# A change to a kernel

A Trainium2 kernel in raw Bass. Each change is traced through the code before it is run; then its result is given, and at the end why.

## The inputs

From the reference program:

~~~python
kernel_name = 'mk_gnn_resnorm_d2_gnn_r8_a955d6'
~~~

The reference program's inputs, by name, type and shape:

~~~text
x: float32 [1250, 768]
src: int32 [20000]
dst: int32 [20000]
L0_gnn_W1: float32 [768, 768]
L0_gnn_a_src1: float32 [8, 96]
L0_gnn_a_dst1: float32 [8, 96]
L0_gnn_b1: float32 [768]
L0_gnn_W2: float32 [768, 768]
L0_gnn_a_src2: float32 [1, 768]
L0_gnn_a_dst2: float32 [1, 768]
L0_gnn_b2: float32 [768]
L1_gnn_W1: float32 [768, 2048]
L1_gnn_a1_src: float32 [4, 512]
L1_gnn_a1_dst: float32 [4, 512]
L1_gnn_b1: float32 [2048]
L1_gnn_W2: float32 [2048, 768]
L1_gnn_a2_src: float32 [1, 768]
L1_gnn_a2_dst: float32 [1, 768]
L1_gnn_b2: float32 [768]
~~~

## The kernel

This version passes the check below. Parts that the changes do not touch are left out, as marked.

~~~python
from contextlib import ExitStack
import concourse.bass as bass
from concourse import mybir
from concourse.alu_op_type import AluOpType as ALU
ACT = mybir.ActivationFunctionType
AX = mybir.AxisListType
F32 = mybir.dt.float32
F16 = mybir.dt.float16
BF16 = mybir.dt.bfloat16
I32 = mybir.dt.int32
U16 = mybir.dt.uint16
BIG = 1e30
SLOPE = 0.2
W_SCALE = 64.0
def gnn_kernel(nc, x, src, dst, w1_0, as1_0, ad1_0, b1_0, w2_0, as2_0, ad2_0, b2_0,
               w1_1, as1_1, ad1_1, b1_1, w2_1, as2_1, ad2_1, b2_1, out):
    N, F = x.shape
    E = src.shape[0]
    P = 125
    T = N // P
    KF = F // 128
    HA, CA = as1_0.shape
    HB, CB = as1_1.shape
    KB = HB * CB // 128
    CC = CB // 128
    FH = F // 2
    PIECES = [(0, 500), (500, 375), (875, 375)]
    HALVES = [(0, FH + 1), (FH + 1, FH)]
    G0, G1, G2, GH = HA, HA + 1, HA + 1 + HB, HA + HB + 2
# ... lines 30 to 38 left out
    x1 = nc.dram_tensor("x1", (N, F), F32, kind="Internal").ap()
    x1t = nc.dram_tensor("x1t", (T, 128, 2 * KF * P), F16, kind="Internal").ap()
    with ExitStack() as ctx:
        def sb(name, shape, dt):
            return ctx.enter_context(nc.sbuf_tensor(name, shape, dt))
        def sem(name):
            return ctx.enter_context(nc.semaphore(name))
        PS = ctx.enter_context(nc.psum_tensor("PS", [128, 8, 512], F32))
        counts = sb("counts", [128, T, N], U16)
        nomask = sb("nomask", [128, T, N], BF16)
        hreg = sb("hreg", [128, T * 8 * 128], F32)
        areg = sb("areg", [128, T * N], F32)
        ring = sb("ring", [128, 4, N], F32)
        p_b = sb("p_b", [128, 2, N], F32)
        wbuf = sb("wbuf", [128, KF * 2 * CB], F16)
        stage = sb("stage", [128, 2, 512], F32)
        arow1 = sb("arow1", [128, 2, CB], F32)
        xt = sb("xt", [128, 2, 2, KF, P], F16)
        zb = sb("zb", [128, N], F32)
        hl_out = sb("hl_out", [128, 2, N], F16)
        ident = sb("ident", [128, 128], F32)
        no_ident = sb("no_ident", [128, P], BF16)
        al_src = sb("al_src", [128, GH, T], F32)
        al_dst = sb("al_dst", [128, GH, T], F32)
        mx = sb("mx", [128, T], F32)
        pcol = sb("pcol", [128, 2, T], F32)
# ... lines 65 to 73 left out
        eps_c = sb("eps_c", [128, 4], F32)
        stats = sb("stats", [128, 2, 6], F32)
        aggr = sb("aggr", [128, 2], F32)
# ... lines 77 to 90 stand in the diff
        assert (at + N + 500) // 2 <= T * N - N
        edges = p_b[:, 0, 0:512].bitcast(I32).rearrange("p (a b e) -> p a b e", a=2, b=2)
        edges_f = p_b[:, 0, 512:1024].rearrange("p (a e) -> p a e", a=4)
# ... lines 94 to 102 left out
        span = ring[0:T, 0, 1030:1032].bitcast(I32)
# ... lines 104 to 106 left out
        hh = h16[:, 0:4 * T * CB].rearrange("p (b l t c) -> p b l t c", b=2, l=2, t=T)
        a32 = areg[:, :].rearrange("p (t n) -> p t n", t=T)
        ahl = a16[:, 0:2 * T * N].rearrange("p (l t n) -> p l t n", l=2, t=T)
        w1a = a16[:, 0:KF * 2 * F].rearrange("p (k l n) -> p k l n", k=KF, l=2)
        w2a = a16[:, 0:HA * 2 * F].rearrange("p (k l n) -> p k l n", k=HA, l=2)
        w2b = a16[:, 0:KB * 2 * F].rearrange("p (k l n) -> p k l n", k=KB, l=2)
        w1b = wbuf[:, :].rearrange("p (k l n) -> p k l n", k=KF, l=2)
        wf = wbuf[:, :].bitcast(F32)
        arow = wf[:, 0:2 * F].rearrange("p (a n) -> p a n", a=2)
        xin = wf[:, 0:2 * F].rearrange("p (a n) -> p a n", a=2)
        b2_b = wf[:, 2 * F:3 * F]
        as_0 = wf[:, 2 * F:2 * F + N]
# ... lines 119 to 128 left out
        junk_lin = zb[:, :].bitcast(BF16)[:, 0:2 * F].rearrange("p (a n) -> p a n", a=2)
        junk_head = hl_out[:, 1, 0:2 * CB].bitcast(BF16).rearrange("p (a n) -> p a n", a=2)
# ... lines 131 to 138 left out
        oh_free = sem("oh_free")
# ... lines 140 to 142 left out
        cb_ready = sem("cb_ready")
        cb_free = sem("cb_free")
# ... lines 145 to 148 left out
        xt_lo = sem("xt_lo")
# ... lines 150 to 153 left out
        ws_stored = [sem(f"ws_stored{i}") for i in range(2)]
        w2_in = sem("w2_in")
# ... lines 156 to 161 stand in the diff
        lin_used_a = sem("lin_used_a")
        lin_used_v = sem("lin_used_v")
# ... lines 164 to 169 left out
        m_done = sem("m_done")
        mt_done = sem("mt_done")
        mt_used = sem("mt_used")
# ... lines 173 to 205 left out
        sum_done = sem("sum_done")
        ones_done = sem("ones_done")
        block = ctx.enter_context(nc.Block())
        D0, D1, D2, D3 = 0, T, 2 * T, 2 * T + HB * T
        HL = {G0: 0, **{G1 + k: 1 + k for k in range(HB)}, G2: HB + 1}
        NW0 = KF * 2
        JOBS = [(CA, FH, w2_0[k * CA:(k + 1) * CA, i * FH:(i + 1) * FH], w2a_s[:, k, :, i * FH:(i + 1) * FH])
                for k in range(HA) for i in range(2)]
        N_W2A = len(JOBS)
        JOBS += [(128, CB, w1_1[j * 128:(j + 1) * 128, k * CB:(k + 1) * CB], w1b_s[k, :, j])
                 for k in range(HB) for j in range(KF)]
# ... lines 217 to 225 left out
        def pieces():
            return enumerate(PIECES)
        @block.gpsimd
# ... lines 229 to 235 stand in the diff
                nc.gpsimd.memset(eps_c[:, i:i + 1], value).then_inc(s_const, 1)
            nc.gpsimd.iota(node_iota, [[1, N]], base=0, channel_multiplier=0,
                           allow_small_or_imprecise_dtypes=True).then_inc(s_const, 1)
            nc.gpsimd.iota(pair_row[:, 0, :], [[1, STEPS_MAX], [0, GRP]], base=1, channel_multiplier=0,
                           allow_small_or_imprecise_dtypes=True).then_inc(s_const, 1)
            nc.gpsimd.iota(pair_row[:, 1, :], [[-1, STEPS_MAX], [0, GRP]], base=1000, channel_multiplier=0,
# ... lines 242 to 245 left out
            nc.gpsimd.affine_select(out=ident[:], in_=ident[:], compare_op=ALU.not_equal, fill=1.0,
# ... lines 247 to 255 left out
            def low_piece(n):
                pool.wait_ge(w_hi, n + 1)
                if n < NW0:
                    rows, w, hi, lo = 128, FH, *[w1a[:, n // 2, l, n % 2 * FH:(n % 2 + 1) * FH] for l in range(2)]
                else:
                    m = n - NW0
                    rows, w, _, to = JOBS[m]
                    hi, lo = [wsp[0:rows, m % 2, l, 0:w] for l in range(2)]
                    if m >= 2:
                        pool.wait_ge(ws_stored[m % 2], 16 * (m // 2))
                nc.gpsimd.tensor_tensor(lo, stage[0:rows, n % 2, 0:w], hi, ALU.subtract).then_inc(w_lo, 1)
                if n >= NW0:
                    pool.wait_ge(w_lo, n + 1)
                    pool.dma_start(to, wsp[0:rows, m % 2, :, 0:w]).then_inc(ws_stored[m % 2], 16)
                if n + 2 < NW0 + len(JOBS):
                    load_piece(n + 2)
            def split_io(jobs):
# ... lines 273 to 280 stand in the diff
            load_piece(1)
            pool.dma_start(xin0[0:P, 0, :], x[0:P, :]).then_inc(x_in[0], 16)
# ... lines 283 to 289 stand in the diff
                pool.wait_ge(xt_ready, t - 1)
                pool.dma_start(xin0[0:P, t % 2, :], x[t * P:(t + 1) * P, :]).then_inc(x_in[t % 2], 16)
# ... lines 292 to 298 stand in the diff
            pool.dma_start(w2a[0:CA], w2a_s).then_inc(w2_in, 16)
            pool.wait_ge(h1_stored, 32 * HA)
            for t in range(T):
                if t >= 2:
                    pool.wait_ge(lin_done, D1 + t - 1)
                else:
                    pool.wait_ge(ul_done, HA)
                pool.dma_start(h1t_a[t % 2], h1s_0[t]).then_inc(h1t_in[t % 2], 16)
# ... lines 307 to 313 stand in the diff
                    pool.wait_ge(x_in_used, t - 1)
                pool.dma_start(xin[0:P, t % 2, :], x[t * P:(t + 1) * P, :]).then_inc(x_in[t % 2], 16)
                if t >= 1:
                    split_io(LATE[T + t - 1])
# ... lines 318 to 324 stand in the diff
                pool.dma_start(arow1[:, 1, :], ad1_1[k].partition_broadcast(128)).then_inc(arow_in, 16)
                if k == 0:
                    for i in range(2):
                        pool.wait_ge(ws_stored[i], 8 * len(JOBS))
                else:
                    pool.wait_ge(lin_done, D2 + k * T)
# ... lines 331 to 333 left out
            for k in range(HB):
                head_inputs(k)
                for t in range(T):
                    n = k * T + t
                    if n >= 2:
# ... lines 339 to 345 stand in the diff
            for t in range(T):
                if t >= 2:
                    pool.wait_ge(lin_done, D3 + t - 1)
# ... lines 349 to 355 stand in the diff
            for t in range(T):
                if t >= 2:
# ... lines 358 to 360 left out
        def _(sp):
            sp.wait_ge(s_fill, 1)
            for i, ids in enumerate((src, dst)):
# ... lines 364 to 373 left out
            def load_as(g):
                if g >= 1:
                    sp.wait_ge(m_done, g)
                if g > G0:
                    sp.wait_ge(lo_done, 10 * HL[g])
                elif g == G0:
                    sp.wait_ge(lin_done, D1 + T)
                sp.dma_start((as_0 if g < HA else as_b)[0:P], as_rows[g].partition_broadcast(P)).then_inc(asb_in, 16)
            def row_of_m(g):
                sp.wait_ge(mt_used, g + 1)
# ... lines 384 to 389 left out
            def store_h1(n, scratch, width, chunk):
# ... lines 391 to 393 left out
                sp.wait_ge(ul_done, n + 1)
                sp.dma_start(scratch[:, :, chunk, 1, :].rearrange("t p n -> p t n"),
# ... lines 396 to 403 stand in the diff
                if g + 2 < HA:
                    load_as(g + 2)
# ... lines 406 to 408 left out
            load_as(G0)
# ... lines 410 to 415 left out
            store_rows(G1, 1, 2)
            load_as(G1)
            row_of_m(G1)
            for k in range(HB):
                if k + 1 < HB:
                    store_rows(G1 + k + 1, 1, 3 + k)
                    load_as(G1 + k + 1)
# ... lines 423 to 426 left out
                if k + 1 < HB:
                    row_of_m(G1 + k + 1)
# ... lines 429 to 431 left out
            store_rows(G2, 1, 2 + HB)
            load_as(G2)
# ... lines 434 to 442 left out
        def _(pe):
            pe.wait_ge(s_const, 11)
            pe.wait_ge(extent_done, 1)
            for a in range(4):
                nc.tensor.transpose(PS[:, 0, a * 128:(a + 1) * 128], edges_f[:, a, :], ident[:])
# ... lines 448 to 463 stand in the diff
                    pe.wait_ge(xt_lo, n)
                pe_wait()
                for k in range(KF):
# ... lines 467 to 473 stand in the diff
                            last = nc.tensor.matmul(o, lhs(k, l), rhs(k, 0, c, w), start=k == 0 and l == 0, stop=k == chunks - 1 and l == 1)
                        if l == 0:
# ... lines 476 to 502 stand in the diff
                            last = nc.tensor.matmul(PS[0:P, q, 0:w], oh_dst[:, slot * GRP + k, :],
                                                    oh_src[:, slot * GRP + k, c:c + w], start=False, stop=False)
                    last.then_inc(oh_free, 1)
                    pe.reg_add(done, done, 1)
                for q, (c, w) in pieces():
                    last = nc.tensor.matmul(PS[0:P, q, 0:w], zeros[:, 0:P], zeros[:, 0:w],
# ... lines 509 to 523 stand in the diff
                nc.tensor.transpose(PS[0:n * T, 7, 0:P], al_src[0:P, g:g + n, :].rearrange("p h t -> p (h t)"),
                                    ident[0:P, 0:P]).then_inc(alt_done, 1)
            def turn_m(g):
                pe.wait_ge(m_done, g + 1)
                nc.tensor.transpose(PS[0:2 * T, 7, P:2 * P], pcol[0:P].rearrange("p a t -> p (a t)"), ident[0:P, 0:P]).then_inc(mt_done, 1)
            def z_step(n, t):
                if t == 1:
                    turn_z(n, CA)
                if 3 <= t < 6:
                    spread_z(n, t - 3)
            def aggregate_0(g):
# ... lines 535 to 537 left out
                for t in range(T):
# ... lines 539 to 541 left out
                    for q, (c, w) in pieces():
                        last = nc.tensor.matmul(PS[:, bank + q, 0:w], h0[0:P, t, g, :], a32[0:P, t, c:c + w],
                                                start=t == 0, stop=t == T - 1)
                    last.then_inc(a_used, 1)
            def turn_z(n, row):
                pe.wait_ge(zi_done, 3 * (n + 1))
                if n < HA:
                    pe.wait_ge(mt_used, min(n + 3, HA))
                elif n < HA + HB:
                    pe.wait_ge(alt_used, min(4 + n - HA, 2 + HB))
                    pe.wait_ge(mt_used, n + 2)
                for t in range(T):
                    last = nc.tensor.transpose(PS[0:P, 7, 2 * P + t:2 * P + t + 1], zb[row:row + 1, t * P:(t + 1) * P],
                                               ident[row:row + 1, row:row + 1])
                last.then_inc(zt_done, 1)
            def spread_z(n, q):
# ... lines 558 to 562 left out
                for t in range(c // P, (c + w) // P):
                    last = nc.tensor.matmul(PS[:, 6, t * P - c:(t + 1) * P - c], rz[0:P, t:t + 1].to_broadcast([P, 128]),
                                            ident[0:P, 0:P], start=True, stop=True)
                last.then_inc(zp_done, 1)
# ... lines 567 to 574 left out
            def second_layer(g, nth, d0, kp, nk, h1t, w2):
                pe.wait_ge(w2_in, 16 if g == G0 else 32)
                for t in range(T):
                    pe.wait_ge(h1t_in[t % 2], 16 * (t // 2 + 1) + (16 * (T // 2) if g == G2 else 0))
                    lin_free(d0 + t)
# ... lines 580 to 582 left out
                    dense([(PS[0:P, b + i, 0:FH], (i * FH, FH)) for i in range(2)],
                          lambda k, l: h1t[t % 2][:, k, l, :], lambda k, l, c, w: w2[0:kp, k, l, c:c + w],
                          nk).then_inc(lin_done, 1)
                turn_scores(g, 1, nth)
# ... lines 587 to 592 stand in the diff
                    for la, lh in ((0, 0), (0, 1), (1, 0)):
                        for i, (c, w) in enumerate(HALVES):
                            last = nc.tensor.matmul(PS[0:P, b + i, 0:w], ahl[0:P, la, t, d * P:(d + 1) * P],
                                                    hl2[0:P, lh, t, c:c + w], start=begin and la + lh == 0,
                                                    stop=end and la == 1)
                    return last
                for t in range(T):
                    pe.wait_ge(lo_done, q0 + t + 1)
                    for d in range(3):
                        last = tile(t, d, 2 * d, t == 0, t == T - 1)
                        if t == T - 1:
                            last.then_inc(o_done, 1)
                for d in range(3, T):
                    pe.wait_ge(o_used, n0 + d - 2)
                    for t in range(T):
                        last = tile(t, d, 2 * (d % 3), t == 0, t == T - 1)
                        if d == T - 1 and t < T - 1:
                            last.then_inc(a_used, 1)
                    last.then_inc(o_done, 1)
# ... lines 612 to 616 left out
            def turn_y(d):
                if d == 0:
                    pe.wait_ge(mt_used, G0 + 1)
                turn_x(T + d, ytile[0:P, d % 2, :], lambda: pe.wait_ge(y_done, d + 1))
            second_layer(G0, 1, D1, CA, HA, h1t_a, w2a)
            def head_features(k, t):
                n = D2 + k * T + t
# ... lines 624 to 627 left out
                if t == 1 and k >= 1:
                    pe.wait_ge(alt_used, 2 + k)
                    if k >= 2:
                        pe.wait_ge(mt_used, G1 + k)
                pe.wait_ge(xt_in[t % 2], 16 * ((k * T + t) // 2 + 1))
                lin_free(n)
                dense([(PS[0:P, 6 + t % 2, 0:CB], (0, CB))],
                      lambda j, l: xt[:, t % 2, l, j, :], lambda j, l, c, w: w1b[:, j, l, c:c + w],
                      KF).then_inc(lin_done, 1)
# ... lines 637 to 642 stand in the diff
                bank = 3 * (p % 2)
                if t == 0 and p >= 2:
# ... lines 645 to 648 left out
                if c1 < 0:
                    pe.wait_ge(lo_done, HL[G1 + k] * T + t + 1)
                    terms = [(ones[0:P, :], 0), (ones[0:P, :], 1)]
                else:
                    hs = [hh[0:P, k % 2, l, t, c1 * 128:(c1 + 1) * 128] for l in range(2)]
                    terms = [(hs[0], 0), (hs[0], 1), (hs[1], 0)]
                for i, (lhs, l) in enumerate(terms):
                    for q, (c, w) in pieces():
                        last = nc.tensor.matmul(PS[:, bank + q, 0:w], lhs, ahl[0:P, l, t, c:c + w],
                                                start=t == 0 and i == 0, stop=t == T - 1 and i == len(terms) - 1)
                if c1 == CC - 1 and t < T - 1:
                    last.then_inc(a_used, 1)
                if t == T - 1:
                    last.then_inc(z_done if c1 < 0 else chunk_done, 1)
# ... lines 663 to 665 left out
            for t in range(3):
                head_features(1, t)
# ... lines 668 to 673 stand in the diff
                if t < T:
                    head_features(1, t)
# ... lines 676 to 678 left out
            for k in range(HB):
                for c1 in range(CC):
                    for t in range(T):
# ... lines 682 to 685 left out
                        if c1 == 1 and t == 6 and k + 1 < HB:
                            turn_m(G1 + k + 1)
                        chunk(k, c1, t)
                if k + 1 < HB:
                    for t in range(T + 1):
                        if t < T and k + 2 < HB:
# ... lines 692 to 694 left out
                    if k + 2 < HB:
                        head_scores(k + 2)
            second_layer(G2, 2 + HB, D3, 128, KB, h1t_b, w2b)
        def a_free(eng, g, t):
            if g == 0:
                eng.wait_ge(lin_done, T)
            elif g == G0:
                eng.wait_ge(lin_done, D1 + T)
            elif g == G2:
                eng.wait_ge(lin_done, D3 + T)
            elif g <= HA:
                eng.wait_ge(a_used, T * (g - 1) + t + 1)
            else:
# ... lines 708 to 710 left out
                elif g == G1:
                    eng.wait_ge(o_done, T)
                else:
                    eng.wait_ge(chunk_done, CC * (g - G1))
# ... lines 715 to 721 left out
        def _(act):
            act.wait_ge(s_const, 11)
            def count_blocks(b):
                for q in range(3):
                    act.wait_ge(cb_ready, 3 * b + q + 1)
                    m = min(T, 4 * q + 4) - 4 * q
                    nc.scalar.activation(counts[0:P, 4 * q:4 * q + m, b * P:(b + 1) * P],
                                         PS[0:P, 3, 0:m * P].rearrange("p (a e) -> p a e", e=P),
                                         ACT.Copy).then_inc(cb_free, 1)
            def high_piece(n, hi, view):
                act.wait_ge(w_in[n % 2], 16 * (n // 2 + 1))
                nc.scalar.activation(view, view, ACT.Copy, scale=W_SCALE).then_inc(w_scaled, 1)
                act.wait_ge(w_scaled, n + 1)
                nc.scalar.activation(hi, view, ACT.Copy).then_inc(w_hi, 1)
# ... lines 736 to 745 left out
            def x_high(n):
                act.wait_ge(xt_ready, n + 1)
                if n < T:
                    if n >= 2:
                        act.wait_ge(lin_done, n - 1)
# ... lines 751 to 761 left out
            def m_out(g):
                act.wait_ge(mt_done, g + 1)
                if g >= 1:
                    act.wait_ge(m_stored, 16 * g)
                nc.scalar.activation(row_out[0:2 * T, 1, :], PS[0:2 * T, 7, P:2 * P], ACT.Copy).then_inc(mt_used, 1)
# ... lines 767 to 796 left out
            def elu_exp(n, width, g, at):
                act.wait_ge(v_done, n + 1)
                nc.scalar.activation(ring[0:width, at + 1, :], ring[0:width, at, :], ACT.Exp,
                                     bias=b1[0:width, g:g + 1]).then_inc(relu_free, 1)
                act.wait_ge(relu_free, n + 1)
                nc.scalar.activation(ring[0:width, at, :], ring[0:width, at, :], ACT.Relu,
                                     bias=b1[0:width, g:g + 1]).then_inc(e_done, 1)
            def elu_high(n, width, at):
                act.wait_ge(u_done, n + 1)
                out_free(act, n)
                nc.scalar.activation(hl_out[0:width, 0, :], ring[0:width, at, :], ACT.Identity,
# ... lines 808 to 811 left out
            for b in range(T):
                act.wait_ge(cnt_done, b + 1)
                if b >= 1:
                    act.wait_ge(cb_ready, 3 * b)
                for q, (c, w) in pieces():
                    nc.scalar.activation(ct[0:P, c:c + w], PS[0:P, q, 0:w], ACT.Copy).then_inc(ct_ready, 1)
                for q, (c, w) in pieces():
                    nc.scalar.activation(nomask[0:P, b, c:c + w], PS[0:P, q, 0:w], ACT.Relu,
# ... lines 820 to 832 stand in the diff
            for g in range(HA + 1):
                if g + 1 < HA:
# ... lines 835 to 850 left out
            def second_layer(g, nth, d0):
                for t in range(T):
                    act.wait_ge(lin_done, d0 + t + 1)
                    b = 2 * (t % 2)
                    nc.scalar.activation(hl2[0:P, 0, t, 0:F].rearrange("p (a n) -> p a n", a=2),
                                         PS[0:P, b:b + 2, 0:FH], ACT.Copy, scale=1.0 / W_SCALE).then_inc(lin_used_a, 1)
# ... lines 857 to 869 left out
            def head_high(k, t):
                n = D2 + k * T + t
                act.wait_ge(lin_done, n + 1)
                nc.scalar.activation(hh[0:P, k % 2, 0, t, :], PS[0:P, 6 + t % 2, 0:CB], ACT.Copy,
                                     scale=1.0 / W_SCALE).then_inc(lin_used_a, 1)
# ... lines 875 to 902 left out
            second_layer(G2, 2 + HB, D3)
        @block.vector
        def _(dve):
            steps = [0]
            sums = [0]
            def junk_free():
                sums[0] += 1
                if sums[0] > 2:
                    dve.wait_ge(sum_done, sums[0] - 2)
                return (sums[0] - 1) % 2
# ... lines 913 to 928 left out
            link(nc.vector.scalar_tensor_tensor(out=touch, in0=most, scalar=tile_edge[:, 0:1], in1=touch,
                                                op0=ALU.is_ge, op1=ALU.mult))
            for i in range(2):
                link(nc.vector.tensor_tensor_reduce(out=touch_junk, in0=touch, in1=pair_row[:, i, :], scale=1.0,
                                                    scalar=0.0, op0=ALU.mult, op1=ALU.max,
                                                    accum_out=span_f[:, i:i + 1]))
            link(nc.vector.tensor_scalar(span_f[:, 2:3], span_f[:, 1:2], -1.0, 1000.0, ALU.mult, ALU.add))
            link(nc.vector.tensor_scalar(span_f[:, 2:3], span_f[:, 2:3], STEPS_MAX - 1.0, None, ALU.min))
            link(nc.vector.scalar_tensor_tensor(out=span_f[:, 3:4], in0=span_f[:, 2:3], scalar=1.0,
                                                in1=span_f[:, 0:1], op0=ALU.add, op1=ALU.max))
            nc.vector.tensor_copy(span, span_f[:, 2:4]).then_inc(span_done, 1)
# ... lines 940 to 951 stand in the diff
                                                edge_cols[:, bass.ds(g * GRP + k, 1)], None, ALU.is_equal)
                        last = nc.vector.tensor_scalar(oh_dst[:, slot * GRP + k, :], node_iota[:, b * P:(b + 1) * P],
                                                       edge_cols[:, bass.ds(g * GRP + k + 256, 1)], None,
                                                       ALU.is_equal)
                    last.then_inc(oh_ready, 1)
                    dve.reg_add(done, done, 1)
            def x_low(n):
                dve.wait_ge(xt_hi, n + 1)
                bank = 4 if n < T else 6
                nc.vector.tensor_tensor(xt[:, n % 2, 1, 0:4, :], PS[:, bank, 0:4 * P].rearrange("p (a e) -> p a e", e=P),
                                        xt[:, n % 2, 0, 0:4, :], ALU.subtract)
                nc.vector.tensor_tensor(xt[:, n % 2, 1, 4:6, :], PS[:, bank + 1, 0:2 * P].rearrange("p (a e) -> p a e", e=P),
                                        xt[:, n % 2, 0, 4:6, :], ALU.subtract).then_inc(xt_lo, 1)
            def scores_0(t):
# ... lines 966 to 969 left out
                for i in range(2):
                    link(nc.vector.tensor_tensor(prod[0:P, i, :].rearrange("p (h c) -> p h c", c=CA),
                                                 h0[0:P, t, :, 0:CA],
                                                 arow[0:P, i, :].rearrange("p (h c) -> p h c", c=CA), ALU.mult))
                for i, al in enumerate((al_src, al_dst)):
# ... lines 975 to 990 stand in the diff
                for t in range(T):
                    if t == 4 and midway:
                        midway()
                    nc.vector.tensor_tensor_reduce(out=junk[0:P, junk_free()], in0=(as_0 if g < HA else as_b)[0:P], in1=nomask[0:P, t, :],
                                                   scale=1.0, scalar=-3e38, op0=ALU.subtract, op1=ALU.max,
                                                   accum_out=mx[0:P, t:t + 1]).then_inc(sum_done, 1)
                dve.wait_ge(sum_done, sums[0])
                link(nc.vector.tensor_tensor(mx[0:P], mx[0:P], al_dst[0:P, g, :], ALU.add))
                link(nc.vector.tensor_scalar(mtmp[0:P], mx[0:P], -BIG / 10, BIG, ALU.is_lt, ALU.mult))
                link(nc.vector.scalar_tensor_tensor(out=mcol[0:P], in0=mx[0:P], scalar=SLOPE, in1=mx[0:P],
                                                    op0=ALU.mult, op1=ALU.max))
                link(nc.vector.tensor_tensor(mcol[0:P], mcol[0:P], mtmp[0:P], ALU.add))
                nc.vector.tensor_scalar(al_low[0:P, g % 2, :], al_src[0:P, g, :], SLOPE, None, ALU.mult)
                nc.vector.tensor_scalar(al_rest[0:P, g % 2, :], al_src[0:P, g, :], 1 - SLOPE, None, ALU.mult)
                nc.vector.tensor_tensor(pcol[0:P, 0, :], al_dst[0:P, g, :], mcol[0:P], ALU.subtract)
                nc.vector.scalar_tensor_tensor(out=pcol[0:P, 1, :], in0=al_dst[0:P, g, :], scalar=SLOPE, in1=mcol[0:P],
                                               op0=ALU.mult, op1=ALU.subtract).then_inc(m_done, 1)
            def weights_of(g, evac=None):
                halves = g in HL
                j0 = g * T
                def sub(t):
# ... lines 1012 to 1016 left out
                    nc.vector.scalar_tensor_tensor(out=ring[0:P, j % 2, :], in0=p_b[0:P, 0, :],
                                                   scalar=al_rest[0:P, g % 2, t:t + 1], in1=p_b[0:P, 1, :],
                                                   op0=ALU.add, op1=ALU.max).then_inc(sub_done, 1)
                def mul(t):
                    j = j0 + t
                    dve.wait_ge(exp_done, j + 1)
                    if halves:
                        if t >= 2:
                            dve.wait_ge(lo_done, HL[g] * T + t - 1)
                        to = ring[0:P, 2 + j % 2, :]
                    else:
                        a_free(dve, g, t)
                        to = a32[0:P, t, :]
                    nc.vector.scalar_tensor_tensor(out=to, in0=ring[0:P, j % 2, :], scalar=1.0, in1=counts[0:P, t, :],
                                                   op0=ALU.min, op1=ALU.mult).then_inc(mul_done, 1)
                def low(t):
                    if halves:
                        j = j0 + t
                        dve.wait_ge(hi_done, HL[g] * T + t + 1)
                        nc.vector.tensor_tensor(ahl[0:P, 1, t, :], ring[0:P, 2 + j % 2, :], ahl[0:P, 0, t, :],
                                                ALU.subtract).then_inc(lo_done, 1)
# ... lines 1038 to 1049 left out
            def elu_scale(n, width, bank, at):
                if n >= 1:
                    dve.wait_ge(ul_done, n)
                for q, (c, w) in pieces():
                    last = nc.vector.tensor_tensor(ring[0:width, at, c:c + w], PS[0:width, bank + q, 0:w],
                                                   zb[0:width, c:c + w], ALU.mult)
                last.then_inc(v_done, 1)
            def elu_sum(n, width, at):
                dve.wait_ge(e_done, n + 1)
                nc.vector.scalar_tensor_tensor(out=ring[0:width, at, :], in0=ring[0:width, at + 1, :], scalar=1.0,
                                               in1=ring[0:width, at, :], op0=ALU.min, op1=ALU.add).then_inc(u_done, 1)
            def elu_low(n, width, at):
                dve.wait_ge(uh_done, n + 1)
                out_free(dve, n)
                nc.vector.scalar_tensor_tensor(out=hl_out[0:width, 1, :], in0=ring[0:width, at, :], scalar=1.0,
                                               in1=hl_out[0:width, 0, :], op0=ALU.subtract,
                                               op1=ALU.subtract).then_inc(ul_done, 1)
            maxima(0)
            for g in range(HA + 1):
# ... lines 1069 to 1080 left out
                        dve.wait_ge(ul_done, g)
                if g < HA:
                    weights_of(g, activate if g >= 1 else None)
# ... lines 1084 to 1089 stand in the diff
                nc.vector.memset(hl2[:, 0, :, F:F + 1], 1.0)
                nc.vector.memset(hl2[:, 1, :, F:F + 1], 0.0)
                dve.wait_ge(arow_in, 64 if g == G0 else 64 + 32 * HB + 32)
                for t in range(T):
                    b = 2 * (t % 2)
                    acc = PS[0:P, b:b + 2, 0:FH]
# ... lines 1096 to 1110 stand in the diff
                n0 = 0 if g == G0 else T
                dve.wait_ge(b_in, 48 if g == G0 else 64)
                for d in range(T):
# ... lines 1114 to 1121 left out
                    link(nc.vector.tensor_tensor(xs, xs, b2_b[0:P], ALU.add))
                    dve.wait_ge(o_done, n + 1)
                    link(nc.vector.tensor_scalar(zcol[0:P], PS[0:P, b + 1, F - FH - 1:F - FH], 1e-16, None, ALU.add))
# ... lines 1125 to 1129 left out
                    nc.vector.scalar_tensor_tensor(out=y[:, 0:FH + 1], in0=PS[0:P, b, 0:FH + 1], scalar=zcol[0:P],
                                                   in1=xs[:, 0:FH + 1], op0=ALU.mult, op1=ALU.add)
                    nc.vector.scalar_tensor_tensor(out=y[:, FH + 1:F], in0=PS[0:P, b + 1, 0:FH - 1], scalar=zcol[0:P],
                                                   in1=xs[:, FH + 1:F], op0=ALU.mult, op1=ALU.add).then_inc(o_used, 1)
                    dve.wait_ge(o_used, n + 1)
                    nc.vector.nop().then_inc(x_in_used, 1)
                    for i in range(2):
                        last = nc.vector.bn_stats(stats[0:P, i, :], y[:, i * FH:(i + 1) * FH])
                    link(last)
# ... lines 1139 to 1141 left out
                    nc.vector.tensor_scalar(y, y, aggr[0:P, 0:1], rstd[0:P, 1:2], ALU.subtract,
                                            ALU.mult).then_inc(y_done, 1)
                    dve.wait_ge(y_done, n + 1)
                    if g == G0:
                        x_low(T + d)
                        dve.wait_ge(xt_lo, T + d + 1)
                        nc.vector.nop().then_inc(yt_lo, 1)
            second_layer(G0, 1, D1)
            link(nc.vector.tensor_scalar(no_ident[0:P], ident[0:P, 0:P], -1.0, 1.0, ALU.mult, ALU.add))
            for pairs, op, by in ((counts, ALU.add, ident), (nomask, ALU.mult, no_ident)):
                flat = pairs[0:P].rearrange("p t n -> p (t n)")
                own = flat[:, 0:(T - 1) * (N + P)].rearrange("p (t n) -> p t n", n=N + P)[:, :, 0:P]
                nc.vector.tensor_tensor(own, own, by[0:P, 0:P].unsqueeze(1).to_broadcast([P, T - 1, P]), op)
                own = flat[:, T * N - P:]
                link(nc.vector.tensor_tensor(own, own, by[0:P, 0:P], op))
            def head_low(k, t):
                n = D2 + k * T + t
                acc = PS[0:P, 6 + t % 2, 0:CB]
                if t == 0:
# ... lines 1161 to 1175 stand in the diff
                elu_scale(n, 128, 3 * ((5 * ((n - HA) // CC) + 1 + (n - HA) % CC) % 2), 0)
                elu_sum(n, 128, 0)
# ... lines 1178 to 1183 left out
            maxima(G1)
            weights_of(G1, lambda t: head_low(1, t + 2) if t + 2 < T else None)
            for k in range(HB):
# ... lines 1187 to 1189 left out
                if k + 1 < HB:
                    maxima(G1 + k + 1, lambda: invert_z(HA + k))
# ... lines 1192 to 1201 left out
                if k + 1 < HB:
                    weights_of(G1 + k + 1, features if k + 2 < HB else None)
            elu(HA + KB - 1)
            second_layer(G2, 2 + HB, D3)
# ... lines 1206 to 1221 left out
~~~

## The check

Each version is built for the chip and then run in the instruction-level simulator with its race detector on. The run must end, and the outputs must be finite and agree with the reference within bounds. A version can fail by a data race, a semaphore race, a deadlock, NaN or inf, wrong values, a read of memory that it has not written, or a refusal by the build. The simulator fills memory that was never written with NaN and refuses most reads of bytes that still belong to an earlier tile.

## Change 1, to the kernel above

~~~diff
--- before.py
+++ after.py
@@ -77,14 +77,15 @@
         rstd = sb("rstd", [128, 2], F32)
         zcol = sb("zcol", [128, 1], F32)
         h16 = hreg[:, :].bitcast(F16)
-        GRP = 4
+        GRP = 2
+        SLOTS = 4
         STEPS_MAX = 256 // GRP
         a16 = areg[:, :].bitcast(F16)
         at = KF * 2 * F
-        oh_src = a16[:, at:at + 2 * GRP * N].rearrange("p (r n) -> p r n", n=N)
-        at += 2 * GRP * N
-        oh_dst = a16[:, at:at + 2 * GRP * P].rearrange("p (r n) -> p r n", n=P)
-        at += 2 * GRP * P
+        oh_src = a16[:, at:at + SLOTS * GRP * N].rearrange("p (r n) -> p r n", n=N)
+        at += SLOTS * GRP * N
+        oh_dst = a16[:, at:at + SLOTS * GRP * P].rearrange("p (r n) -> p r n", n=P)
+        at += SLOTS * GRP * P
         node_iota = a16[:, at:at + N]
         zeros = a16[:, at + N:at + N + 500]
         ct = areg[:, T * N - N:T * N]
@@ -156,6 +157,7 @@
         w1b_in = sem("w1b_in")
         arow_in = sem("arow_in")
         arow_used = sem("arow_used")
+        al_sum = sem("al_sum")
         b_in = sem("b_in")
         b_ready = sem("b_ready")
         lin_done = sem("lin_done")
@@ -229,7 +231,7 @@
         def _(pool):
             nc.gpsimd.memset(edges, 5000).then_inc(s_fill, 1)
             nc.gpsimd.memset(ident[:], 0.0).then_inc(s_fill, 1)
-            nc.gpsimd.memset(zeros, 0.0).then_inc(oh_free, 2)
+            nc.gpsimd.memset(zeros, 0.0).then_inc(oh_free, SLOTS)
             nc.gpsimd.memset(bigc[:], BIG).then_inc(s_const, 1)
             nc.gpsimd.memset(ones[:], 1.0).then_inc(s_const, 1)
             for i, value in enumerate((1e-5, 1e-16, 1.0, -1.0)):
@@ -273,8 +275,8 @@
                 for m in jobs:
                     low_piece(NW0 + m)
             def arows(n, view, a_s, a_d, used):
-                if used:
-                    pool.wait_ge(arow_used, used)
+                if n:
+                    pool.wait_ge(*used)
                 pool.dma_start(view[:, 0, :], a_s.partition_broadcast(128)).then_inc(arow_in, 16)
                 pool.dma_start(view[:, 1, :], a_d.partition_broadcast(128)).then_inc(arow_in, 16)
             load_piece(0)
@@ -283,7 +285,7 @@
             pool.dma_start(xin0[0:P, 1, :], x[P:2 * P, :]).then_inc(x_in[1], 16)
             for n in range(NW0):
                 low_piece(n)
-            arows(0, arow, as1_0.rearrange("h c -> (h c)"), ad1_0.rearrange("h c -> (h c)"), 0)
+            arows(0, arow, as1_0.rearrange("h c -> (h c)"), ad1_0.rearrange("h c -> (h c)"), None)
             pool.dma_start(b1[0:CA, 0:HA], b1_0.rearrange("(h c) -> c h", c=CA), allow_slow_non_contiguous=True).then_inc(b_in, 16)
             pool.dma_start(b1[:, HA:HA + KB], b1_1.rearrange("(h c) -> c h", c=128), allow_slow_non_contiguous=True).then_inc(b_in, 16)
             for t in range(2, T):
@@ -292,7 +294,7 @@
                 split_io(EARLY[t - 2])
             split_io(EARLY[T - 2])
             split_io(EARLY[T - 1])
-            arows(1, arow, as2_0.rearrange("h c -> (h c)"), ad2_0.rearrange("h c -> (h c)"), T)
+            arows(1, arow, as2_0.rearrange("h c -> (h c)"), ad2_0.rearrange("h c -> (h c)"), (arow_used, 1))
             for i in range(2):
                 pool.wait_ge(ws_stored[i], 8 * N_W2A)
             pool.wait_ge(a_used, T * HA)
@@ -307,7 +309,7 @@
                 if t >= 1:
                     split_io(LATE[t - 1])
             split_io(LATE[T - 1])
-            pool.wait_ge(arow_used, 2 * T)
+            pool.wait_ge(al_sum, 2 * T)
             pool.dma_start(b2_b, b2_0.partition_broadcast(128)).then_inc(b_in, 16)
             for t in range(T):
                 if t >= 2:
@@ -318,7 +320,7 @@
             split_io(LATE[2 * T - 1])
             def head_inputs(k):
                 if k >= 1:
-                    pool.wait_ge(arow_used, (2 + k) * T)
+                    pool.wait_ge(al_sum, (1 + k) * 2 * T)
                 else:
                     pool.wait_ge(x_in_used, T)
                 pool.dma_start(arow1[:, 0, :], as1_1[k].partition_broadcast(128)).then_inc(arow_in, 16)
@@ -339,7 +341,7 @@
                         pool.wait_ge(lin_done, D2 + n - 1)
                     pool.dma_start(xt[:, t % 2].rearrange("p l k n -> p (l k n)"), x1t[t]).then_inc(xt_in[t % 2], 16)
             pool.wait_ge(lin_done, D2 + HB * T)
-            arows(2, arow, as2_1.rearrange("h c -> (h c)"), ad2_1.rearrange("h c -> (h c)"), (2 + HB) * T)
+            arows(2, arow, as2_1.rearrange("h c -> (h c)"), ad2_1.rearrange("h c -> (h c)"), (al_sum, (1 + HB) * 2 * T))
             pool.wait_ge(chunk_done, CC * HB)
             pool.dma_start(w2b, w2b_s).then_inc(w2_in, 16)
             pool.wait_ge(h1_stored, 32 * (HA + KB))
@@ -349,7 +351,7 @@
                 else:
                     pool.wait_ge(ul_done, HA + KB)
                 pool.dma_start(h1t_b[t % 2], h1s_1[t]).then_inc(h1t_in[t % 2], 16)
-            pool.wait_ge(arow_used, (3 + HB) * T)
+            pool.wait_ge(al_sum, (2 + HB) * 2 * T)
             pool.dma_start(b2_b, b2_1.partition_broadcast(128)).then_inc(b_in, 16)
             for i in range(2):
                 pool.wait_ge(y_stored[i], 16 * (T // 2))
@@ -396,8 +398,8 @@
                              hl_out[0:width, 1, :].rearrange("p (t n) -> p t n", n=P)).then_inc(h1_stored, 16)
             store_rows(0, HA, 0)
             load_as(0)
+            load_as(1)
             row_of_m(0)
-            load_as(1)
             for g in range(HA + 1):
                 if g + 1 < HA:
                     row_of_m(g + 1)
@@ -448,16 +450,14 @@
             for a in range(4):
                 last = nc.tensor.transpose(PS[0:T, 1, a * 128:(a + 1) * 128], extent_rep[:, a, :], ident[:])
             last.then_inc(edge_turned, 1)
-            def turn_counts(b):
+            def turn_counts(b, q):
                 pe.wait_ge(ct_ready, 3 * (b + 1))
-                for q in range(3):
-                    n = 3 * b + q
-                    if n >= 1:
-                        pe.wait_ge(cb_free, n)
-                    for st in range(4 * q, min(T, 4 * q + 4)):
-                        last = nc.tensor.transpose(PS[0:P, 3, (st - 4 * q) * P:(st - 4 * q + 1) * P],
-                                                   ct[0:P, st * P:(st + 1) * P], ident[0:P, 0:P])
-                    last.then_inc(cb_ready, 1)
+                if 3 * b + q >= 1:
+                    pe.wait_ge(cb_free, 3 * b + q)
+                for st in range(4 * q, min(T, 4 * q + 4)):
+                    last = nc.tensor.transpose(PS[0:P, 3, (st - 4 * q) * P:(st - 4 * q + 1) * P],
+                                               ct[0:P, st * P:(st + 1) * P], ident[0:P, 0:P])
+                last.then_inc(cb_ready, 1)
             def turn_x(n, tile, pe_wait):
                 bank = 4 if n < T else 6
                 if n >= 1:
@@ -467,7 +467,7 @@
                     last = nc.tensor.transpose(PS[:, bank + k // 4, (k % 4) * P:(k % 4 + 1) * P],
                                                tile[:, k * 128:(k + 1) * 128], ident[0:P, 0:P])
                 last.then_inc(xt_ready, 1)
-            def dense(outs, lhs, rhs, chunks):
+            def dense(outs, lhs, rhs, chunks, between=None):
                 for k in range(chunks):
                     for l in range(2):
                         for o, (c, w) in outs:
@@ -476,27 +476,33 @@
                             for o, (c, w) in outs:
                                 last = nc.tensor.matmul(o, lhs(k, 0), rhs(k, 1, c, w), start=False,
                                                         stop=False)
+                            if between:
+                                between(k)
                 return last
             def lin_free(n):
                 if n >= 2:
                     pe.wait_ge(lin_used_a, n - 1)
                     pe.wait_ge(lin_used_v, n - 1)
+                    if n > T + 1:
+                        pe.wait_ge(al_sum, 2 * (n - 1 - T))
             def turn_first(t):
                 turn_x(t, xin0[0:P, t % 2, :], lambda: pe.wait_ge(x_in[t % 2], 16 * (t // 2 + 1)))
             turn_first(0)
             pe.wait_ge(span_done, 1)
             done = pe.alloc_register("steps_done")
             pe.reg_mov(done, 0)
+            def span_of(b):
+                return (pe.value_load(span[b:b + 1, 0:1], min_val=0, max_val=STEPS_MAX - 1),
+                        pe.value_load(span[b:b + 1, 1:2], min_val=1, max_val=STEPS_MAX))
+            lo, hi = span_of(0)
             for b in range(T):
-                lo = pe.value_load(span[b:b + 1, 0:1], min_val=0, max_val=STEPS_MAX - 1)
-                hi = pe.value_load(span[b:b + 1, 1:2], min_val=1, max_val=STEPS_MAX)
                 if b >= 1:
                     pe.wait_ge(cnt_free, 3 * b)
                 for q, (c, w) in pieces():
                     nc.tensor.matmul(PS[0:P, q, 0:w], zeros[:, 0:P], zeros[:, 0:w], start=True, stop=False)
                 with pe.Fori(lo, hi, 1) as g:
                     cnt = pe.snap(done, min_val=0, max_val=T * STEPS_MAX)
-                    slot = cnt % 2
+                    slot = cnt % SLOTS
                     pe.wait_ge(oh_ready, cnt + 1)
                     for k in range(GRP):
                         for q, (c, w) in pieces():
@@ -509,15 +515,16 @@
                                             start=False, stop=True)
                 last.then_inc(cnt_done, 1)
                 if b + 1 < T:
+                    lo, hi = span_of(b + 1)
                     turn_first(b + 1)
+                pe.wait_ge(xt_lo, b + 1)
                 if b == 0:
                     pe.wait_ge(w_lo, NW0)
                 if b >= 1:
                     pe.wait_ge(lin_used_a, b)
                 dense([(PS[0:P, 6 + i, 0:FH], (i * FH, FH)) for i in range(2)],
                       lambda k, l: xt[:, b % 2, l, k, :], lambda k, l, c, w: w1a[:, k, l, c:c + w],
-                      KF).then_inc(lin_done, 1)
-                turn_counts(b)
+                      KF, lambda k: turn_counts(b, k // 2) if k % 2 else None).then_inc(lin_done, 1)
             pe.wait_ge(lin_used_a, T)
             def turn_scores(g, n, nth):
                 pe.wait_ge(al_done, nth + 1)
@@ -587,6 +594,7 @@
                 turn_m(g)
                 pe.wait_ge(lin_used_a, d0 + T)
                 pe.wait_ge(lin_used_v, d0 + T)
+                pe.wait_ge(al_sum, 2 * d0)
                 q0 = HL[g] * T
                 n0 = 0 if g == G0 else T
                 def tile(t, d, b, begin, end):
@@ -637,6 +645,7 @@
             def head_scores(k):
                 pe.wait_ge(lin_used_a, D2 + (k + 1) * T)
                 pe.wait_ge(lin_used_v, D2 + (k + 1) * T)
+                pe.wait_ge(al_sum, 2 * (D2 + k * T))
                 turn_scores(G1 + k, 1, 2 + k)
             def chunk(k, c1, t):
                 p = 5 * k + 1 + c1
@@ -668,6 +677,7 @@
             pe.wait_ge(alt_used, 3)
             pe.wait_ge(lin_used_a, D2 + T + 2)
             pe.wait_ge(lin_used_v, D2 + T + 2)
+            pe.wait_ge(al_sum, 2 * (D2 + 2))
             turn_m(G1)
             pe.wait_ge(mt_used, G1 + 1)
             for t in range(3, T + 5):
@@ -820,13 +830,13 @@
                                          bias=bigc[0:P], scale=-BIG).then_inc(cnt_free, 1)
                 if b + 1 < T:
                     x_high(b + 1)
+                count_blocks(b)
                 act.wait_ge(lin_done, b + 1)
                 for i in range(2):
                     last = nc.scalar.activation(h0[0:P, b, 4 * i:4 * i + 4, 0:CA],
                                                 PS[0:P, 6 + i, 0:FH].rearrange("p (h c) -> p h c", c=CA),
                                                 ACT.Copy, scale=1.0 / W_SCALE)
                 last.then_inc(lin_used_a, 1)
-                count_blocks(b)
                 split_early(b)
             scores_out(HA, 0)
             m_out(0)
@@ -940,12 +950,13 @@
             dve.wait_ge(span_done, 1)
             done = dve.alloc_register("steps_done")
             dve.reg_mov(done, 0)
-            def one_hots(b):
-                lo = dve.value_load(span[b:b + 1, 0:1], min_val=0, max_val=STEPS_MAX - 1)
-                hi = dve.value_load(span[b:b + 1, 1:2], min_val=1, max_val=STEPS_MAX)
+            def span_of(b):
+                return (dve.value_load(span[b:b + 1, 0:1], min_val=0, max_val=STEPS_MAX - 1),
+                        dve.value_load(span[b:b + 1, 1:2], min_val=1, max_val=STEPS_MAX))
+            def one_hots(b, lo, hi):
                 with dve.Fori(lo, hi, 1) as g:
                     cnt = dve.snap(done, min_val=0, max_val=T * STEPS_MAX)
-                    slot = cnt % 2
+                    slot = cnt % SLOTS
                     dve.wait_ge(oh_free, cnt + 1)
                     for k in range(GRP):
                         nc.vector.tensor_scalar(oh_src[:, slot * GRP + k, :], node_iota,
@@ -975,16 +986,16 @@
                     link(nc.vector.tensor_reduce(al[0:P, 0:HA, t],
                                                  prod[0:P, i, :].rearrange("p (h c) -> p h c", c=CA), AX.X, ALU.add))
                 nc.vector.nop().then_inc(lin_used_v, 1)
+            lo, hi = span_of(0)
             for b in range(T):
-                one_hots(b)
-                if b == 0:
-                    x_low(0)
+                one_hots(b, lo, hi)
                 if b + 1 < T:
-                    x_low(b + 1)
+                    lo, hi = span_of(b + 1)
+                x_low(b)
                 if b >= 1:
                     scores_0(b - 1)
             scores_0(T - 1)
-            nc.vector.nop().then_inc(arow_used, T)
+            nc.vector.nop().then_inc(arow_used, 1)
             nc.vector.nop().then_inc(al_done, 1)
             def maxima(g, midway=None):
                 dve.wait_ge(asb_in, 16 * (g + 1))
@@ -1084,6 +1095,13 @@
                 else:
                     for t in range(T):
                         activate(t)
+            def scores(n, g, t, to, acc, weights):
+                if n > T:
+                    dve.wait_ge(al_sum, 2 * (n - T))
+                for i, al in enumerate((al_src, al_dst)):
+                    nc.vector.tensor_tensor_reduce(out=to[0:P, i], in0=acc, in1=weights[0:P, i], scale=1.0 / W_SCALE,
+                                                   scalar=0.0, op0=ALU.mult, op1=ALU.add,
+                                                   accum_out=al[0:P, g, t:t + 1]).then_inc(al_sum, 1)
             def second_layer(g, nth, d0):
                 if g == G2:
                     dve.wait_ge(chunk_done, CC * HB)
@@ -1096,15 +1114,10 @@
                     dve.wait_ge(lin_used_a, d0 + t + 1)
                     nc.vector.scalar_tensor_tensor(out=hl2[0:P, 1, t, 0:F].rearrange("p (a n) -> p a n", a=2), in0=acc,
                                                    scalar=1.0 / W_SCALE, in1=hl2[0:P, 0, t, 0:F].rearrange("p (a n) -> p a n", a=2),
-                                                   op0=ALU.mult, op1=ALU.subtract)
-                    for i, al in enumerate((al_src, al_dst)):
-                        nc.vector.tensor_tensor_reduce(out=junk_lin[0:P, junk_free()].rearrange("p (a n) -> p a n", a=2), in0=acc,
-                                                              in1=arow[0:P, i, :].rearrange("p (a n) -> p a n", a=2), scale=1.0 / W_SCALE,
-                                                              scalar=0.0, op0=ALU.mult, op1=ALU.add,
-                                                              accum_out=al[0:P, g, t:t + 1]).then_inc(sum_done, 1)
-                    dve.wait_ge(sum_done, sums[0])
-                    nc.vector.nop().then_inc(lin_used_v, 1)
-                nc.vector.nop().then_inc(arow_used, T)
+                                                   op0=ALU.mult, op1=ALU.subtract).then_inc(lin_used_v, 1)
+                    scores(d0 + t, g, t, junk_lin.rearrange("p i (a n) -> p i a n", a=2), acc,
+                           arow.rearrange("p i (a n) -> p i a n", a=2))
+                dve.wait_ge(al_sum, 2 * d0)
                 nc.vector.nop().then_inc(al_done, 1)
                 maxima(g)
                 weights_of(g)
@@ -1161,15 +1174,11 @@
                     dve.wait_ge(arow_in, 64 + 32 * (k + 1))
                 dve.wait_ge(lin_used_a, n + 1)
                 nc.vector.scalar_tensor_tensor(out=hh[0:P, k % 2, 1, t, :], in0=acc, scalar=1.0 / W_SCALE,
-                                               in1=hh[0:P, k % 2, 0, t, :], op0=ALU.mult, op1=ALU.subtract)
-                for i, al in enumerate((al_src, al_dst)):
-                    nc.vector.tensor_tensor_reduce(out=junk_head[0:P, junk_free()], in0=acc, in1=arow1[0:P, i, :],
-                                                          scale=1.0 / W_SCALE, scalar=0.0, op0=ALU.mult, op1=ALU.add,
-                                                          accum_out=al[0:P, G1 + k, t:t + 1]).then_inc(sum_done, 1)
-                dve.wait_ge(sum_done, sums[0])
-                nc.vector.nop().then_inc(lin_used_v, 1)
-                nc.vector.nop().then_inc(arow_used, 1)
+                                               in1=hh[0:P, k % 2, 0, t, :], op0=ALU.mult,
+                                               op1=ALU.subtract).then_inc(lin_used_v, 1)
+                scores(n, G1 + k, t, junk_head, acc, arow1)
                 if t == T - 1:
+                    dve.wait_ge(al_sum, 2 * (n + 1 - T))
                     nc.vector.nop().then_inc(al_done, 1)
             def elu(n):
                 dve.wait_ge(chunk_done, n - HA + 1)
~~~

### Trace

1. Hunks in diff order.
- GRP 4→2, SLOTS=4, STEPS_MAX 64→128; `oh_src`, `oh_dst` sized SLOTS*GRP.
- New semaphore `al_sum`; `oh_free` seed 2→SLOTS.
- Pool waits on `arow_used` become `al_sum`, except arows(1), which waits `arow_used` 1.
- SP: `load_as(1)` goes before `row_of_m(0)`.
- PE: `turn_counts(b, q)` runs inside `dense` through `between`; `lin_free` adds `al_sum`; `span_of` is loaded one block ahead; `xt_lo` wait added; slot = cnt % SLOTS.
- PE: `al_sum` waits in second_layer, head_scores and before turn_m(G1).
- ACT: `count_blocks(b)` goes before the `lin_done` wait.
- DVE: one_hots takes lo and hi, x_low(b) replaces x_low(b+1), new `scores`, `lin_used_v` moves onto the subtract.

2. Sizes. PIECES give N=1250, so T=10; x_low uses 4+2 chunks, so KF=6 and F=768. Slot rows were 2*4=8 and are now 4*2=8. `at` is therefore unchanged, and node_iota, zeros, ct and the assert are too. The pair_row pattern is 128*2=256 elements, as 64*4 was. Column index g*GRP+k reaches 127*2+1=255, and +256 gives 511, inside 512. An untouched block gives lo=min(1000,127)=127 and hi=128, within max_val. The lines making `most` and `tile_edge` are left out.

3. Slot ring. Does the one-hot writer overrun? The seed is 4 and DVE waits `oh_free` cnt+1: cnt 0..3 pass at once, and cnt 4 (slot 0) needs 5, meaning PE finished step 0. PE waits `oh_ready` cnt+1 before slot cnt%4. Rows slot*2+k reach 7. The four-deep ring matches its seed.

4. `between` placement. If it ran for both l, turn_counts would run twice. Its indent is that of `for o` under `if l == 0`, so it runs once per k. Odd k = 1, 3, 5 give q = 0, 1, 2. After k=5, l=0 the l=1 matmuls still follow, so `last` is the stop matmul and carries `lin_done`. The open groups are in banks 6 and 7 and the transposes go to bank 3. `first_mm` clears only its own bank, as the Trainium skill's PSUM page states, so the open sums are kept.

5. Cycle between PE and ACT? For b=0: PE waits ct_ready 3, which ACT supplies after cnt_done 1. ACT then does x_high(1), needing xt_ready 2, and PE issued turn_first(1) before dense. At q=1 PE waits cb_free 1, from count_blocks q=0; at q=2, cb_free 2. ACT count_blocks needs cb_ready 1, 2, 3, all sent before `lin_done` 1, and only then does ACT wait for it. For b=5: q=0 waits ct_ready 18 and cb_free 15. For b=9: ct_ready 30, cb_free up to 29. Had ACT kept the old order it would hang; the moved line is what prevents that. ct is rewritten only after `cb_ready` 3*b.

6. x_low order. b=0: one_hots(0), x_low(0) raises xt_lo to 1; turn_first(1) waits xt_lo 1; dense(0) waits 1. DVE gets there because PE's steps of block 0 need only one_hots(0). Block b: x_low(b) waits xt_hi b+1, from x_high(b) in ACT's iteration b-1. Last: x_low(9) gives 10 and dense(9) has its own wait 10. xt parity: x_high(n) waits lin_done n-1, i.e. dense(n-2) finished, and x_low(n) follows it through xt_hi. Bank 4 is rewritten by turn_first(b+1) only after xt_lo b+1. scores_0(b-1) comes after x_low(b) and needs h0 of b-1, which ACT gives without DVE's later work.

7. Pool in the same phase: tile t is sent after EARLY[t-3], whose high pieces ACT does in iteration t-3. ACT's x_high(t) is in iteration t-1. No loop there.

8. span loads. `span` is in ring slot 0 and rows 1 to 9 are now read earlier than before, after span_done. Loading sooner cannot meet a later overwrite. Loop b ends before lo and hi are rebound.

9. SP. load_as(1) waits m_done 1. maxima(0) raises that after its sum_done wait, so the reads of as_0 are over and its asb_in 16 wait has passed. Nothing there depends on row_of_m(0). row_of_m(0) needs mt_used 1, which needs the same m_done.

10. al_sum totals. Each tile n >= T adds 2, so after tile n the value is 2*(n+1-T). lin_free(n) protects the bank of n-2: needs 2*(n-1-T), as written. n=T and T+1 follow layer-0 tiles, which add none. second_layer G0: 2*d0=20, and T tiles give 20. G2: D3=(2+HB)T, tiles done (2+HB)T, again 2*D3. head_scores(k): tiles T+(k+1)T = D2+kT. Before turn_m(G1): t=0 and 1 of head 1 must be over, tile D2+T+1, giving 2*(D2+2). It writes bank 7, and t=2 is in bank 6.

11. Pool totals. b2_b, and xin over arow: 2T=20, all G0 scores. head_inputs(k): (1+k)*2T covers heads 0..k-1. arows(2): (1+HB)*2T; last: (2+HB)*2T. `arow_used` is raised once, after linked scores_0 reads, and its one printed waiter asks for 1.

12. Same-engine hazards, because the per-tile sum_done wait is gone. Junk row i of tile n was last written by tile n-1; `dve.wait_ge(al_sum, 2 * (n - T))` covers both. Rows i=0 and 1 differ. Accumulators al_src and al_dst are read only after the full count waits, in second_layer and at t == T-1. Could a non-final head tile leave junk in hl_out[:,1] unfinished before elu_low? weights_of(G1) calls head_low(1, t+2) up to t=7, which is head_low(1,9), and that waits for all before the elus. `features` is left out. The maxima `junk` placement is left out too.

13. Does the early `lin_used_v` free a bank still read by scores? All printed PE waits on it that precede reuse of banks (lin_free, second_layer, head_scores, before turn_m(G1)) now have an al_sum partner. hl2 and hh low parts are written by the very instruction that increments, so the signal is a completion one. al_sum has one incrementing engine, in order.

14. Operands. TTR reads one PSUM tensor (acc) and one SBUF tensor. junk_lin and arow become [P,2,FH] at index i, matching acc; junk_head and arow1 at index i are [P,CB]. PE never waits on an al_sum that DVE produces only after that PE work: each tile's scores need `lin_used_a` and its own earlier count, the first tile of a layer or head also `arow_in`, and those of G2 `chunk_done` too.

15. Weighing: no fault follows from the printed lines. The riskiest new access is the score reduction reading PSUM after `lin_used_v`, closed by `pe.wait_ge(al_sum, 2 * (n - 1 - T))` and its partners. The residual risk is in the left-out lines on features and junk. The forecast is a pass.

Verdict before the run: it passes the check (chance of passing: 86 in 100).

### Result

The version failed with a data race.

~~~text
RaceCondition: Single-core race (core 0)
WRITE(pcol) without proper synchronization with prior op READ(pcol) which is PE instruction #1118, but this WRITE is only synchronized with PE instructions through #1117.
Prior Instruction I-2825 :  PE Matmult wait:S[m_done]>=1 out=[dt.float32@PS_set+3709:[[4096, 20], [1, 125]]] in=[dt.float32@ident_set:[[128, 125], [1, 125]], dt.float32@pcol_set:[[20, 125], [1, 20]]] start_tensor_calc=True stop_tensor_calc=True is_transpose=True tile_size=(128, 32) tile_position=(0, 0)  update:S[mt_done]++1
Current Instruction I-11858 : DVE TensorTensor out=[dt.float32@pcol_set:[[20, 125], [1, 10]]] in=[dt.float32@al_dst_set+10:[[140, 125], [1, 10]], dt.float32@mcol_set:[[10, 125], [1, 10]]] op=AluOpType.subtract 
~~~

## Trying a fix

PE #1118 is turn_m(0): it waits m_done 1 and reads pcol. The DVE write takes al_dst at offset 10, so it is maxima(1), ordered only through PE #1117. In the old order, load_as(1) followed row_of_m(0), whose mt_used 1 wait passed to DVE through asb_in 32. The change moved load_as(1) ahead, so asb_in 32 needs only m_done 1. Step 9 checked as_0 and missed pcol. The same path kept turn_m(1) from rewriting bank 7, columns P:2P, before ACT m_out(0) had read them. A repair must put mt_used g before pcol is written; mt_done would cover the first hazard only. A wait in maxima keeps the early load. The later loads still follow the preceding row_of_m; for G1 that is likely, as lines are left out.

~~~diff
--- before.py
+++ after.py
@@ -1014,4 +1014,6 @@
                 nc.vector.tensor_scalar(al_low[0:P, g % 2, :], al_src[0:P, g, :], SLOPE, None, ALU.mult)
                 nc.vector.tensor_scalar(al_rest[0:P, g % 2, :], al_src[0:P, g, :], 1 - SLOPE, None, ALU.mult)
+                if g >= 1:
+                    dve.wait_ge(mt_used, g)
                 nc.vector.tensor_tensor(pcol[0:P, 0, :], al_dst[0:P, g, :], mcol[0:P], ALU.subtract)
                 nc.vector.scalar_tensor_tensor(out=pcol[0:P, 1, :], in0=al_dst[0:P, g, :], scalar=SLOPE, in1=mcol[0:P],
~~~

mt_used 1 follows mt_done 1, so both the pcol read and the bank 7 read end before m_done 2. The kernel before the change already made maxima(1) wait for the same count, only earlier, so no cycle is expected. Increment g+1 of mt_used needs m_done g+1, which follows this wait, so it cannot race. The remaining risk is a later fault that this one hid, in the unprinted features or junk lines. Chance of passing: 83 in 100.

The patched version passed the check.

The pass confirms that the missing order before the `pcol` write was the fault met. It does not test the bank 7 order alone, and the patched version was not run on a chip. "A repair must put mt_used g before pcol is written" is too strong: that write needs only `mt_done` g. The patch cures the fault and keeps the early load; the tail of `maxima(1)` now waits for ACT's `m_out(0)`. Putting `load_as(1)` back behind `row_of_m(0)` would also do. The order for G1 was a guess at left-out lines, marked as likely.

## Why change 1 failed

A buffer with one copy may be rewritten only after its last reader has finished. That order may come through a chain of waits, and a link that is taken out needs another order in its place. Here the link was SP's program order: `sp.wait_ge(mt_used, g + 1)` at the head of `row_of_m(0)` stood in front of the load that `maxima(1)` waits for.

On a chip the hazard is real (not run). The Trainium skill's architecture page calls unsynced concurrent access to the same memory a real hazard; a late transpose would read g = 1 values for row 0.

The trace in hindsight. Step 9 went wrong where it stated "Nothing there depends on row_of_m(0)". It noted that `mt_used` 1 needs `m_done` 1, but did not ask who received `mt_used` 1 through the load.

Listing what waits on `asb_in` leads to `maxima(1)`. Its writes include `pcol`, declared `[128, 2, T]` with no g index, unlike `al_low` and `al_rest`, which use `g % 2`. Its reader `turn_m` is printed, and the printed part of `maxima` in the failing version has no wait on `mt_done` or `mt_used`. For the loads of rows 2 to HA - 1, the loop's order `row_of_m(g + 1)` before `load_as(g + 2)` keeps the link, which marks row 1 as the one that lost it.

Step 15 consequently stated that "no fault follows from the printed lines", which is false, since the lost link can be read from them, and named the score reduction's read of PSUM as the riskiest access. The recount of the `al_sum` totals in steps 10 and 11 holds.

To carry over. When a DMA issue is moved ahead of another routine on its queue, list the waits it no longer sits behind, and check every buffer, in SBUF or PSUM, whose rewrite was ordered behind those waits through its completion semaphore, as well as the DMA's own destination.
